# A change to a kernel

A Trainium2 kernel in Tile for eight cores. Each change is traced through the code before it is run; then its result is given, and at the end why.

## The inputs

From the reference program:

~~~python
kernel_name = 'mk_recurrent_d1_jaxref_r8_0623eb'
~~~

The reference program's inputs, by name, type and shape, before any split over the cores:

~~~text
L0_attn_hidden_states: bfloat16 [8, 512, 128]
L0_attn_Wq: bfloat16 [128, 128]
L0_attn_bq: bfloat16 [128]
L0_attn_Wk: bfloat16 [128, 128]
L0_attn_bk: bfloat16 [128]
L0_attn_Wv: bfloat16 [128, 128]
L0_attn_bv: bfloat16 [128]
L0_attn_Wo: bfloat16 [128, 128]
L0_attn_bo: bfloat16 [128]
L0_attn_lambda_q1: bfloat16 [16]
L0_attn_lambda_k1: bfloat16 [16]
L0_attn_lambda_q2: bfloat16 [16]
L0_attn_lambda_k2: bfloat16 [16]
L0_attn_ln_w: bfloat16 [128]
L0_attn_ln_b: bfloat16 [128]
L0_ffn_W1: bfloat16 [8, 128, 512]
L0_ffn_b1: bfloat16 [8, 512]
L0_ffn_W2: bfloat16 [8, 512, 128]
L0_ffn_b2: bfloat16 [8, 128]
~~~

## The kernel

This version passes the check below.

~~~python
import numpy as np
import concourse.bass as bass
import concourse.tile as tile
from concourse import mybir
from concourse.replica_groups import get_cc_xor_peer_info
from concourse.masks import make_identity, make_upper_triangular
_N = 8
F32 = mybir.dt.float32
BF = mybir.dt.bfloat16
ALU = mybir.AluOpType
ACT = mybir.ActivationFunctionType
AX = mybir.AxisListType
ET = mybir.EngineType
F16 = mybir.dt.float16
I32 = mybir.dt.int32
def input_shard_spec():
    return {"L0_attn_hidden_states": (("core_a", "core_b", "hbm"), None, None)}
class _Plan:
    LAT = {"PE": 200, "DVE": 130, "ACT": 145, "POOL": 110, "SP": 2300}
    def __init__(self, tokens):
        self.ops, self.tokens, self.ready = [], dict(tokens), {}
    def avail(self, key, t):
        self.ready[key] = t
    def op(self, eng, dur, fn, r=(), w=(), alloc=None, boost=0, lift=0, after=""):
        r = r.split() if isinstance(r, str) else list(r)
        w = w.split() if isinstance(w, str) else list(w)
        alts = list(zip(eng, dur)) if isinstance(eng, tuple) else [(eng, dur)]
        self.ops.append(dict(eng=alts[0][0], dur=alts[0][1], alts=alts, fn=fn, r=r, w=w, alloc=alloc, boost=boost, lift=lift, after=after.split(), id=len(self.ops)))
    def lat(self, p, eng):
        if p["eng"] == eng == "PE":
            return 0
        return self.LAT[p["eng"]] + (45 if eng == "PE" else 0)
    def run(self, t0):
        ops, n = self.ops, len(self.ops)
        preds = [set() for _ in range(n)]
        lastw, readers, users = {}, {}, {}
        soft, tail = set(), {}
        for o in ops:
            i = o["id"]
            for k in o["after"]:
                if k in tail:
                    preds[i].add(tail[k])
                    soft.add((tail[k], i))
                tail[k] = i
            for k in o["r"] + o["w"]:
                if k in lastw:
                    preds[i].add(lastw[k])
                users.setdefault(k, []).append(i)
            for k in o["w"]:
                preds[i].update(readers.get(k, ()))
                lastw[k] = i
                readers[k] = []
            for k in o["r"]:
                readers.setdefault(k, []).append(i)
            preds[i].discard(i)
        succs = [[] for _ in range(n)]
        for i in range(n):
            for p in preds[i]:
                succs[p].append(i)
        level = [0.0] * n
        for i in reversed(range(n)):
            o = ops[i]
            best = 0
            for s in succs[i]:
                best = max(best, level[s] + (0 if (i, s) in soft else self.lat(o, ops[s]["eng"])))
            level[i] = best + o["dur"] + o["boost"]
        holders = {}
        for o in ops:
            if o["alloc"]:
                holders[o["id"]] = (o["alloc"][0], set(users[o["alloc"][1]]))
        free = {k: [0.0] * v for k, v in self.tokens.items()}
        engt = dict(t0)
        end, left, order = [None] * n, set(range(n)), []
        pend = {}
        while left:
            best = None
            for i in left:
                o = ops[i]
                if any(end[p] is None for p in preds[i]):
                    continue
                if o["alloc"] and not free[o["alloc"][0]]:
                    continue
                pick = None
                for eng, dur in o["alts"]:
                    t = max([engt[eng]] + [self.ready.get(k, 0) for k in o["r"]] + [end[p] + (0 if (p, i) in soft else self.lat(ops[p], eng)) for p in preds[i]])
                    if o["alloc"]:
                        t = max(t, min(free[o["alloc"][0]]))
                    cost = t + dur + (500 if eng == "ACT" and 7000 < t < 24800 else 0)
                    if pick is None or cost < pick[3]:
                        pick = (t, eng, dur, cost)
                key = (pick[0], -level[i] - o["lift"], i)
                if best is None or key < best[0]:
                    best = (key, i, pick)
            _, i, (t, eng, dur, _) = best
            o = ops[i]
            o["eng"], o["dur"] = eng, dur
            end[i] = t + o["dur"]
            engt[o["eng"]] = end[i]
            left.discard(i)
            order.append((t, len(order), i))
            if o["alloc"]:
                f = free[o["alloc"][0]]
                f.remove(min(f))
                pend[i] = holders[i]
            for a in list(pend):
                tok, us = pend[a]
                if not (us & left):
                    free[tok].append(max(end[u] + self.LAT[ops[u]["eng"]] * (ops[u]["eng"] != "PE") for u in us))
                    del pend[a]
        LG = []
        for t, _, i in order:
            n0 = int(self.nc.get_next_instruction_name()[2:])
            ops[i]["fn"](ops[i]["eng"]) if len(ops[i]["alts"]) > 1 else ops[i]["fn"]()
            n1 = int(self.nc.get_next_instruction_name()[2:])
            LG.append("%d %d %s %d %d %s" % (n0, n1, ops[i]["eng"], round(t), ops[i]["dur"], "+".join(ops[i]["w"])))
        print("\n".join("OPMAP " + q for q in LG))
def kernel(tc, ins, outs):
    nc = tc.nc
    x_d = ins["L0_attn_hidden_states"]
    out_d = outs[0]
    V, S, G, T, SY = nc.vector, nc.scalar, nc.gpsimd, nc.tensor, nc.sync
    from contextlib import ExitStack
    with ExitStack() as es:
        cst = es.enter_context(tc.sbuf_pool(name="cst", bufs=1))
        pss = es.enter_context(tc.psum_pool(name="pss", bufs=3))
        psm = es.enter_context(tc.psum_pool(name="psm", bufs=5))
        def ct(shape, dt, name):
            return cst.tile(shape, dt, name=name)
        es.enter_context(tc.manual_schedule(engines={ET.PE, ET.Activation, ET.DVE, ET.Pool, ET.SP}))
        W, cols = {}, {}
        def colload(eng, nm):
            cols[nm] = ct([128, 1], BF, nm)
            eng.dma_start(out=cols[nm][:], in_=ins["L0_attn_" + nm][:].rearrange("(p o) -> p o", o=1))
        def wload(eng, nm):
            W[nm] = ct([128, 128], BF, nm)
            eng.dma_start(out=W[nm][:], in_=ins["L0_attn_" + nm][:, :])
        x = ct([128, 4, 128], BF, "x")
        SY.dma_start(out=x[:], in_=x_d[:, :, :].flatten().rearrange("(p t d) -> p t d", p=128, t=4))
        wload(S, "Wk")
        S.preload_act_table_set("natural_log_exp_and_others")
        wload(SY, "Wq")
        colload(SY, "bk")
        colload(SY, "bq")
        wload(SY, "Wv")
        bvb = ct([128, 128], BF, "bvb")
        SY.dma_start(out=bvb[:], in_=ins["L0_attn_bv"][:].rearrange("(o d) -> o d", o=1).broadcast_to([128, 128]))
        b1 = ct([128, 8, 4], BF, "b1")
        SY.dma_start(out=b1[:], in_=ins["L0_ffn_b1"][:, :].rearrange("e (p j) -> p e j", p=128))
        w1 = ct([128, 8, 512], BF, "w1")
        w2 = ct([128, 8, 4, 128], BF, "w2")
        b2T = ct([128, 8], BF, "b2T")
        bo = ct([1, 128], BF, "bo")
        SY.dma_start(out=w1[:, 0:4], in_=ins["L0_ffn_W1"][0:4, :, :].rearrange("e d f -> d e f"))
        SY.dma_start(out=b2T[:], in_=ins["L0_ffn_b2"][:, :].rearrange("e d -> d e"))
        SY.dma_start(out=w2[:, 0:2], in_=ins["L0_ffn_W2"][0:2, :, :].rearrange("e (p j) d -> p e j d", p=128))
        wload(SY, "Wo")
        colload(SY, "ln_w")
        colload(SY, "ln_b")
        SY.dma_start(out=bo[:], in_=ins["L0_attn_bo"][:].rearrange("(o d) -> o d", o=1))
        lam4 = ct([128, 4, 16], BF, "lam4")
        zt = ct([128, 512], BF, "zt")
        V.memset(zt[:], 0.0)
        ident = ct([128, 128], BF, "ident")
        make_identity(nc, ident[:])
        pii = ct([128, 1], I32, "pii")
        G.iota(pii[:], pattern=[[0, 1]], base=0, channel_multiplier=1)
        thr = ct([128, 33], F32, "thr")
        G.iota(thr[:], pattern=[[1, 33]], base=-16, channel_multiplier=0, allow_small_or_imprecise_dtypes=True)
        iota8 = ct([128, 8], F32, "iota8")
        G.iota(iota8[:], pattern=[[1, 8]], base=0, channel_multiplier=0, allow_small_or_imprecise_dtypes=True)
        for i, nm in enumerate(["lambda_q1", "lambda_q2", "lambda_k1", "lambda_k2"]):
            G.dma_start(out=lam4[:, i, :], in_=ins["L0_attn_" + nm][:].rearrange("(o d) -> o d", o=1).broadcast_to([128, 16]))
        tri = ct([128, 128], BF, "tri")
        iotaS = ct([128, 512], F16, "iotaS")
        va = ct([128, 4, 4, 32], BF, "va")
        Bx = ct([1, 11], F32, "Bx")
        xs = ct([128, 1024], BF, "xs")
        ysb = [ct([128, 512], BF, f"ysb{i}") for i in range(4)]
        km = ct([128, 8, 512], BF, "km")
        lnv = ct([128, 4], F32, "lnv")
        mhalf = ct([128, 4], F32, "mhalf")
        V.memset(mhalf[:], -0.5)
        epsc = ct([128, 1], F32, "epsc")
        V.memset(epsc[:], 1e-5)
        onesb = ct([128, 128], BF, "onesb")
        V.memset(onesb[:], 1.0)
        z33 = ct([128, 33], F32, "z33")
        V.memset(z33[:], 0.0)
        cum = ct([128, 33], BF, "cum")
        V.memset(cum[:, 0:1], 0.0)
        V.memset(km[:, 2:8, :], 0.0)
        B = {}
        def bank(pool, tag, shape, dt=F32):
            t = pool.tile([128, 512 if dt == F32 else 1024], dt, name=tag, tag=tag)
            names = "abc"[:len(shape) - 1]
            v = t[:, 0:int(np.prod(shape[1:]))]
            return v if len(shape) == 2 else v.rearrange("p (" + " ".join(names) + ") -> p " + " ".join(names), **dict(zip(names[1:], shape[2:])))
        def mm(name, shape, dt=F32):
            B[name] = bank(psm, "m", shape, dt)
        P = _Plan({"m": 5, "ps": 3})
        op = P.op
        for k, t in dict(x=2400, Wk=2700, Wq=3000, bk=3200, bq=3600, Wv=4100, bvb=4500, b1=5200, w1a=6700, b2T=7100, w2a=8000,
                         Wo=8200, lnw=8300, lnb=8400, bo=8500, lam=4800, cI=1200, cP=1500).items():
            P.avail(k, t)
        for i in range(9):
            def warm(i=i):
                if i == 0:
                    mm("wu", [128, 512])
                T.matmul(B["wu"][:], zt[:, 0:128], zt[:], start=True, stop=True, skip_group_check=True)
            op("PE", 427, warm, "", "wu", alloc=("m", "wu") if i == 0 else None)
        op("POOL", 60, lambda: G.tensor_scalar(thr[:, 2:17], thr[:, 2:17], -1.0, 1.0 - 2.0 ** -24, ALU.add, ALU.mult), "", "thr", boost=9000)
        op("POOL", 30, lambda: G.memset(thr[:, 0:2], -1e30), "", "thr", boost=9000)
        op("POOL", 30, lambda: G.memset(thr[:, 32:33], 1e30), "", "thr", boost=9000)
        op("POOL", 530, lambda: make_upper_triangular(nc, tri[:], val=1.0, diag=False), "", "cT", boost=3000)
        op("POOL", 500, lambda: G.iota(iotaS[:], pattern=[[1, 512]], base=0, channel_multiplier=0, allow_small_or_imprecise_dtypes=True), "", "cS", boost=2000)
        op("POOL", 455, lambda: G.memset(va[:], 0.0), "", "c2")
        op("POOL", 60, lambda: G.memset(va[:, :, :, 16:17], 1.0), "", "c2")
        op("POOL", 30, lambda: G.memset(Bx[:, 10:11], 512.0), "", "c2")
        op("POOL", 30, lambda: G.memset(Bx[:, 0:1], 0.0), "", "c2")
        op("POOL", 455, lambda: G.memset(xs[:, 512:1024], 0.0), "", "c4")
        for i in range(4):
            op("POOL", 455, lambda i=i: G.memset(ysb[i][:], 0.0), "", f"ysb{i}")
        st = ct([128, 4, 6], F32, "st")
        mv = ct([128, 4, 2], F32, "mv")
        rstd = ct([128, 4], F32, "rstd")
        xn = ct([128, 4, 128], BF, "xn")
        xnT = ct([128, 512], BF, "xnT")
        qT = ct([128, 512], BF, "qT")
        kT = ct([128, 512], BF, "kT")
        bqf = ct([128, 2], F32, "bqf")
        hidx = ct([128, 1], F32, "hidx")
        hm = ct([128, 8], F32, "hm")
        pi2 = ct([128, 1], I32, "pi2")
        def cp(eng, out, in_):
            S.copy(out, in_) if eng == "ACT" else V.tensor_copy(out, in_)
        def cpb(eng, out, in_, bias):
            if eng == "ACT":
                S.activation(out, in_, ACT.Identity, bias=bias)
            else:
                V.tensor_scalar(out, in_, bias, None, ALU.add)
        def hs(hf):
            return slice(256 * hf, 256 * hf + 256)
        for hf in range(2):
            sl = slice(2 * hf, 2 * hf + 2)
            for t in (2 * hf, 2 * hf + 1):
                op("DVE", 202, lambda t=t: V.bn_stats(st[:, t, :], x[:, t, :]), "x", f"st{t}")
                op("DVE", 75, lambda t=t: V.bn_aggr(mv[:, t, :], st[:, t, :]), f"st{t}", f"mv{t}")
            op("ACT", 188, lambda sl=sl: S.activation(lnv[:, sl], mv[:, sl, 1], ACT.Ln, bias=epsc[:]), f"mv{2*hf} mv{2*hf+1}", f"lnv{hf}", boost=2000)
            op("ACT", 95, lambda sl=sl: S.activation(rstd[:, sl], lnv[:, sl], ACT.Exp, scale=-0.5), f"lnv{hf}", f"rstd{hf}", boost=2000)
            if hf == 1:
                op("ACT", 1283, lambda: S.preload_act_table_set("exp_and_others"), "rstd0 rstd1", "tab", boost=20000)
            for tt in range(2):
                t = 2 * hf + tt
                op("DVE", 223, lambda t=t: V.tensor_scalar(xn[:, t, :], x[:, t, :], mv[:, t, 0:1], rstd[:, t:t + 1], ALU.subtract, ALU.mult), f"x mv{t} rstd{hf}", f"xn{t}")
                def tr(t=t, tt=tt, hf=hf):
                    if tt == 0:
                        mm(f"pt{hf}", [128, 2, 128], BF)
                    T.transpose(B[f"pt{hf}"][:, tt, :], xn[:, t, :], ident[:])
                op("PE", 107, tr, f"xn{t} cI", f"pt{hf}", alloc=("m", f"pt{hf}") if tt == 0 else None)
            op(("DVE", "ACT") , (198, 264), lambda eng, hf=hf: cp(eng, xnT[:, hs(hf)], B[f"pt{hf}"][:].rearrange("p a b -> p (a b)")), f"pt{hf}", f"xnT{hf}")
            def pkq(nm, w, hf=hf):
                mm(f"{nm}{hf}", [128, 256])
                T.matmul(B[f"{nm}{hf}"][:], W[w][:], xnT[:, hs(hf)], start=True, stop=True)
            op("PE", 107, lambda f=pkq: f("pk", "Wk"), f"xnT{hf} Wk", f"pk{hf}", alloc=("m", f"pk{hf}"))
            op("PE", 107, lambda f=pkq: f("pq", "Wq"), f"xnT{hf} Wq", f"pq{hf}", alloc=("m", f"pq{hf}"))
            if hf == 0:
                op("DVE", 69, lambda: V.tensor_copy(bqf[:, 1:2], cols["bk"][:]), "bk", "bkf")
                op("DVE", 69, lambda: V.tensor_copy(bqf[:, 0:1], cols["bq"][:]), "bq", "bqf")
                op("DVE", 70, lambda: V.tensor_single_scalar(pi2[:], pii[:], 4, ALU.arith_shift_right), "cP", "pi2")
                op("DVE", 70, lambda: V.tensor_copy(hidx[:], pi2[:]), "pi2", "hidx")
                op("DVE", 133, lambda: V.tensor_scalar(hm[:], iota8[:], hidx[:], None, ALU.is_equal), "hidx cP", "hm")
            op(("DVE", "ACT"), (392, 358), lambda eng, hf=hf: cpb(eng, kT[:, hs(hf)], B[f"pk{hf}"][:], bqf[:, 1:2]), f"pk{hf} bkf", f"kT{hf}")
            op("ACT", 358, lambda hf=hf: cpb("ACT", qT[:, hs(hf)], B[f"pq{hf}"][:], bqf[:, 0:1]), f"pq{hf} bqf", f"qT{hf}", boost=2000 * (hf == 0))
            for h in range(2):
                op("DVE", 196, lambda h=h, hf=hf: V.tensor_scalar(km[:, h, hs(hf)], kT[:, hs(hf)], hm[:, h:h + 1], None, ALU.mult), f"kT{hf} hm", f"km{h}_{hf}", boost=6000)
        for h in range(2, 8):
            op("SP", 400, lambda h=h: SY.dma_start(out=km[16 * h:16 * h + 16, h, :], in_=kT[16 * h:16 * h + 16, :]), "kT0 kT1", f"km{h}_0 km{h}_1", boost=8000)
        op("SP", 400, lambda: SY.dma_start(out=w2[:, 2:4], in_=ins["L0_ffn_W2"][2:4, :, :].rearrange("e (p j) d -> p e j d", p=128)), "", "w2c spq")
        op("SP", 400, lambda: SY.dma_start(out=w1[:, 4:8], in_=ins["L0_ffn_W1"][4:8, :, :].rearrange("e d f -> d e f")), "", "w1b spq")
        op("SP", 400, lambda: SY.dma_start(out=w2[:, 4:8], in_=ins["L0_ffn_W2"][4:8, :, :].rearrange("e (p j) d -> p e j d", p=128)), "", "w2b spq")
        lp = ct([128, 2, 16], F32, "lp")
        ls = ct([128, 2], F32, "ls")
        le = ct([128, 2], F32, "le")
        nlam = ct([128, 1], F32, "nlam")
        wvd = ct([128, 64], BF, "wvd")
        bvd = ct([128, 64], F32, "bvd")
        op("POOL", 202, lambda: G.tensor_tensor(lp[:], lam4[:, 0:2, :], lam4[:, 2:4, :], ALU.mult), "lam", "lp", boost=3000)
        op("DVE", 102, lambda: V.tensor_reduce(ls[:], lp[:], axis=AX.X, op=ALU.add), "lp", "ls", boost=3000)
        op("ACT", 95, lambda: S.activation(le[:], ls[:], ACT.Exp), "ls", "le", boost=3000)
        op("DVE", 73, lambda: V.scalar_tensor_tensor(nlam[:], le[:, 1:2], -0.8, le[:, 0:1], ALU.add, ALU.subtract), "le", "nlam", boost=3000)
        op("DVE", 130, lambda: V.scalar_tensor_tensor(wvd[:], W["Wv"][:, 64:128], nlam[:], W["Wv"][:, 0:64], ALU.mult, ALU.add), "nlam Wv", "wvd", boost=3000)
        op("DVE", 130, lambda: V.scalar_tensor_tensor(bvd[:], bvb[:, 64:128], nlam[:], bvb[:, 0:64], ALU.mult, ALU.add), "nlam bvb", "bvd", boost=3000)
        def pvals():
            mm("pv", [128, 4, 64])
            for t in range(4):
                T.matmul(B["pv"][:, t, :], xnT[:, t * 128:(t + 1) * 128], wvd[:], start=True, stop=True, skip_group_check=True)
        op("PE", 114, pvals, "xnT0 xnT1 wvd P8", "pv", alloc=("m", "pv"), boost=3000, lift=30000)
        op("DVE", 335, lambda: V.tensor_tensor(va[:, :, :, 0:16], B["pv"][:].rearrange("p t (h d) -> p t h d", h=4),
                                               bvd[:].rearrange("p (h d) -> p h d", h=4).unsqueeze(1).to_broadcast([128, 4, 4, 16]), ALU.add), "pv bvd c2", "va", boost=3000, lift=30000)
        chunks = [(hf, h, kp) for kp in range(2) for hf in range(2) for h in range(2)]
        chunks += [(hf, h, kp) for hf in range(2) for h in range(2, 4) for kp in range(2)]
        chunks += [(hf, h, kp) for hf in range(2) for kp in range(2) for h in range(4, 8)]
        pst, Pt, OT, OX = {}, {}, {}, {}
        at = ct([128, 4, 8, 16], BF, "at")
        rec = ct([128, 4, 8], F32, "rec")
        OTs = ct([128, 4, 256], BF, "OTs")
        sel = ident[:].rearrange("p (g c) -> p g c", g=4)[:, :, 0:17]
        def qk(i, k2):
            hf, h, kp = chunks[i]
            if k2 == 0:
                pst[i] = pss.tile([128, 2, 256], F32, name="ps", tag="ps")
            kt = 2 * kp + k2
            T.matmul(pst[i][:, k2, :], km[:, h, kt * 128:(kt + 1) * 128], qT[:, hs(hf)], start=True, stop=True, skip_group_check=True)
        def ex(i):
            Pt[i] = ct([128, 2, 256], BF, f"P{i}")
            S.activation(Pt[i][:], pst[i][:], ACT.Exp, scale=0.25)
        def pvb(hf, st_, kps):
            if 0 in kps:
                OT[hf, st_] = bank(psm, "m", [128, 256])
            for kp in kps:
                for k2 in range(2):
                    for g in range(4):
                        T.matmul(OT[hf, st_][32 * g:32 * g + 32, :], va[:, 2 * kp + k2, g, :], Pt[chunks.index((hf, 4 * st_ + g, kp))][:, k2, :],
                                 start=(kp == 0 and k2 == 0), stop=(kp == 1 and k2 == 1), skip_group_check=True, tile_position=(0, 32 * g))
        def oxt(hf, st_):
            OX[hf, st_] = bank(psm, "m", [128, 2, 4, 17])
            for qt in range(2):
                T.matmul(OX[hf, st_][:, qt, :, :], OTs[:, 2 * hf + st_, qt * 128:(qt + 1) * 128], sel, start=True, stop=True, skip_group_check=True)
        def onorm(hf, st_):
            r = rec[:, 2 * hf:2 * hf + 2, 4 * st_:4 * st_ + 4]
            V.tensor_tensor(at[:, 2 * hf:2 * hf + 2, 4 * st_:4 * st_ + 4, :], OX[hf, st_][:, :, :, 0:16], r.unsqueeze(3).to_broadcast([128, 2, 4, 16]), ALU.mult)
        LF = [30000, 8000]
        for i, (hf, h, kp) in enumerate(chunks):
            for k2 in range(2):
                op("PE", 131, lambda i=i, k2=k2: qk(i, k2), f"km{h}_{kp} qT{hf}", f"ps{i}", alloc=("ps", f"ps{i}") if k2 == 0 else None, after="qk")
            op("ACT", 478, lambda i=i: ex(i), f"ps{i}", f"P{i}", after="ex")
            for hf_, s_ in [(0, 0), (1, 0), (0, 1), (1, 1)]:
                mine_ = [j for j, c in enumerate(chunks) if c[0] == hf_ and c[1] // 4 == s_]
                last = (hf_, s_) == (1, 1)
                if i == mine_[-1] or (last and i == mine_[3]):
                    kps = [0, 1] if not last else ([1] if i == mine_[-1] else [0])
                    rd = " ".join(f"P{j}" for j in mine_ if chunks[j][2] in kps)
                    op("PE", 212 + 262 * len(kps), lambda a=hf_, b=s_, c=tuple(kps): pvb(a, b, c), rd + " va", f"OT{hf_}{s_}", alloc=("m", f"OT{hf_}{s_}") if 0 in kps else None, lift=30000 * ((hf_, s_) != (1, 1)))
                    if i == mine_[-1]:
                        op(("DVE", "ACT"), (330, 264), lambda eng, a=hf_, b=s_: cp(eng, OTs[:, 2 * a + b, :], OT[a, b]), f"OT{hf_}{s_}", f"OTs{hf_}{s_}", lift=LF[hf_ * s_])
                        op("PE", 90, lambda a=hf_, b=s_: oxt(a, b), f"OTs{hf_}{s_} cI", f"OX{hf_}{s_}", alloc=("m", f"OX{hf_}{s_}"), lift=LF[hf_ * s_])
                        op("DVE", 115, lambda a=hf_, b=s_: V.reciprocal(rec[:, 2 * a:2 * a + 2, 4 * b:4 * b + 4], OX[a, b][:, :, :, 16]), f"OX{hf_}{s_}", f"rec{hf_}{s_}", lift=LF[hf_ * s_])
                        op("DVE", 200, lambda a=hf_, b=s_: onorm(a, b), f"OX{hf_}{s_} rec{hf_}{s_}", f"at{hf_}{s_}", lift=LF[hf_ * s_])
        sa, sx, rr, ve = (ct([128, 4], F32, nm) for nm in ["sa", "sx", "rr", "ve"])
        OH = ct([128, 8, 4], BF, "OH")
        GE = ct([128, 33, 4], BF, "GE")
        R9 = ct([128, 9, 4], F32, "R9")
        mva, rsa = "mv0 mv1 mv2 mv3", "rstd0 rstd1"
        for dur, fn, r, w in [
            (142, lambda: G.tensor_tensor(sa[:], x[:, :, 0], x[:, :, 1], ALU.add), "x", "sa"),
            (142, lambda: G.tensor_tensor(sa[:], sa[:], mv[:, :, 0], ALU.subtract), mva, "sa"),
            (142, lambda: G.tensor_tensor(sa[:], sa[:], mv[:, :, 0], ALU.subtract), mva, "sa"),
            (140, lambda: G.tensor_single_scalar(ve[:], mv[:, :, 1], 1e-5, ALU.add), mva, "ve"),
            (142, lambda: G.tensor_tensor(rr[:], rstd[:], rstd[:], ALU.mult), rsa, "rr"),
            (142, lambda: G.tensor_tensor(sx[:], sa[:], rstd[:], ALU.mult), rsa + " sa", "sx"),
            (142, lambda: G.tensor_tensor(rr[:], rr[:], ve[:], ALU.mult), "ve", "rr"),
            (175, lambda: G.tensor_scalar(rr[:], rr[:], -0.5, 1.5, ALU.mult, ALU.add), "", "rr"),
            (142, lambda: G.tensor_tensor(sx[:], sx[:], rr[:], ALU.mult), "rr", "sx"),
        ]:
            op("POOL", dur, fn, r, w, boost=9000)
        op("DVE", 200, lambda: V.tensor_tensor(GE[:], sx[:].unsqueeze(1).to_broadcast([128, 33, 4]), thr[:].unsqueeze(2).to_broadcast([128, 33, 4]), ALU.is_ge), "sx thr", "GE", boost=4000)
        win = GE[:, 0:9, :].rearrange("p b t -> p (b t)")
        win = bass.AP(win.tensor, win.offset, [list(win.ap[0]), [1, 36], [32, 4]])
        op("DVE", 210, lambda: V.tensor_reduce(R9[:].rearrange("p b t -> p (b t)"), win, axis=AX.X, op=ALU.add), "GE", "R9", boost=4000)
        op("DVE", 102, lambda: V.tensor_tensor(OH[:], R9[:, 0:8, :], R9[:, 1:9, :], ALU.subtract), "R9", "OH", boost=4000)
        pos = ct([128, 4], F32, "pos")
        pp = ct([128, 8, 4], F32, "pp")
        cnt = ct([1, 9], F32, "cnt")
        ints = ct([1, 18], I32, "ints")
        perm = ct([128, 4, 512], BF, "perm")
        oh = OH[:].rearrange("p b t -> p (b t)")
        op("DVE", 116, lambda: V.tensor_tensor_scan(cum[:, 1:33], oh, z33[:, 0:32], 0.0, ALU.add, ALU.add), "OH", "cum", boost=4000)
        def counts():
            mm("pc", [128, 72])
            T.matmul(B["pc"][:, 0:32], tri[:], oh, start=True, stop=False, skip_group_check=True)
            T.matmul(B["pc"][:, 0:32], onesb[:], cum[:, 0:32], start=False, stop=True, skip_group_check=True)
            T.matmul(B["pc"][:, 36:69], onesb[:], cum[:], start=True, stop=True, skip_group_check=True)
        op("PE", 90, counts, "OH cum cT", "pc", alloc=("m", "pc"), boost=4000)
        op("DVE", 102, lambda: V.tensor_tensor(pp[:].rearrange("p b t -> p (b t)"), B["pc"][:, 0:32], oh, ALU.mult), "pc OH", "pp", boost=4000)
        op("DVE", 102, lambda: V.tensor_reduce(pos[:], pp[:].rearrange("p b t -> p t b"), axis=AX.X, op=ALU.add), "pp", "pos", boost=4000)
        op("DVE", 70, lambda: V.tensor_copy(Bx[:, 1:10], B["pc"][0:1, 36:69:4]), "pc c2", "Bx", boost=6000)
        op("POOL", 159, lambda: G.tensor_tensor(cnt[:], Bx[:, 2:11], Bx[:, 0:9], ALU.subtract), "Bx", "cnt", boost=6000)
        op("POOL", 195, lambda: G.tensor_single_scalar(ints[:, 0:9], cnt[:], 1.0, ALU.max), "cnt", "intc", boost=6000)
        op("POOL", 131, lambda: G.tensor_copy(ints[:, 9:18], Bx[:, 0:9]), "Bx", "ints", boost=3000)
        for t in range(4):
            op("DVE", 263, lambda t=t: V.tensor_scalar(perm[:, t, :], iotaS[:], pos[:, t:t + 1], None, ALU.is_equal), "pos cS", f"perm{t}", boost=4000)
            def pxs(t=t):
                if t == 0:
                    mm("px", [128, 512])
                T.matmul(B["px"][:], xn[:, t, :], perm[:, t, :], start=(t == 0), stop=(t == 3))
            op("PE", 220, pxs, f"xn{t} perm{t}", "px", alloc=("m", "px") if t == 0 else None, boost=4000)
        op(("DVE", "ACT"), (598, 480), lambda eng: cp(eng, xs[:, 0:512], B["px"][:]), "px c4", "xs", boost=4000)
        regs = {}
        why = "range bounds are prefix sums of counts of 512 tokens"
        def loadc(eng):
            _, c = nc.values_load_multi_w_load_instructions(ints[0:1, 0:9], engines=[eng], min_val=1, max_val=512, skip_runtime_bounds_check_because=why)
            regs[eng] = list(c)
        def loads_():
            _, s = nc.values_load_multi_w_load_instructions(ints[0:1, 11:18], engines=[ET.Pool], min_val=0, max_val=512, skip_runtime_bounds_check_because=why)
            regs["s"] = [0, 0] + list(s)
        op("PE", 330, lambda: loadc(ET.PE), "intc", "rPE", boost=6000)
        op("DVE", 330, lambda: loadc(ET.DVE), "intc", "rDVE", boost=6000)
        b1f = ct([128, 8, 4], F32, "b1f")
        b2h = ct([128, 8], F32, "b2h")
        op("POOL", 140, lambda: G.tensor_copy(b1f[:], b1[:]), "b1", "b1f")
        op("POOL", 140, lambda: G.tensor_single_scalar(b2h[:], b2T[:], 0.5, ALU.mult), "b2T", "b2h")
        op("POOL", 310, loads_, "ints", "rP")
        xe, hT = {0: xs, 1: xs}, {}
        yAB = [ct([128, 1024], BF, "yA"), ct([128, 1024], BF, "yB")]
        nest = [266, 348, 114, 40, 10, 10, 40, 114, 82]
        for e in range(2, 9):
            def cpx(e=e):
                xe[e] = ct([128, 512], BF, f"xe{e}")
                G.tensor_copy(xe[e][:], xs[:, bass.ds(regs["s"][e], 512)])
            op("POOL", 550, cpx, "xs rP c4", f"xe{e}")
        for e in range(9):
            pr, vr = T.shape_register(e % 4), V.shape_register(e % 4)
            half = "a" if e % 8 < 4 else "b"
            n = nest[e]
            hT[e] = ct([128, 4, 512], BF, f"hT{e}")
            op("PE", 100, lambda e=e, pr=pr: T.move_shape([pr], [[(1, regs[ET.PE][e])]]), "rPE", f"pr{e%4}")
            op("DVE", 60, lambda e=e, vr=vr: V.move_shape([vr], [[(1, regs[ET.DVE][e])]]), "rDVE", f"vr{e%4}")
            for j in range(4):
                def w1m(e=e, j=j, pr=pr):
                    mm(f"ph{e}_{j}", [128, 512])
                    T.matmul(B[f"ph{e}_{j}"][:].shape_from_register(pr), w1[:, e % 8, j:512:4], xe[e][:, 0:512].shape_from_register(pr), start=True, stop=True)
                op("PE", max(30, n * 0.47), w1m, ("xs " if e < 2 else f"xe{e} ") + f"w1{half} pr{e%4}", f"ph{e}_{j}", alloc=("m", f"ph{e}_{j}"), lift=20000)
                op("DVE", 138 + n * 1.04, lambda e=e, j=j, vr=vr: V.tensor_scalar(hT[e][:, j, :].shape_from_register(vr), B[f"ph{e}_{j}"][:].shape_from_register(vr), b1f[:, e % 8, j:j + 1], 0.0, ALU.add, ALU.max),
                   f"ph{e}_{j} vr{e%4} b1f", f"hT{e}_{j}")
            for j in range(4):
                def w2m(e=e, j=j, pr=pr):
                    if j == 0:
                        mm(f"py{e}", [128, 512])
                    T.matmul(B[f"py{e}"][:].shape_from_register(pr), w2[:, e % 8, j, :], hT[e][:, j, :].shape_from_register(pr), start=(j == 0), stop=(j == 3))
                op("PE", max(30, n * 0.47), w2m, f"hT{e}_{j} w2{'c' if e in (2, 3) else half} pr{e%4}", f"py{e}", alloc=("m", f"py{e}") if j == 0 else None, lift=20000)
            op("DVE", 138 + n * 1.04, lambda e=e, vr=vr: V.tensor_scalar(ysb[e % 4][:].shape_from_register(vr), B[f"py{e}"][:].shape_from_register(vr), 0.5, b2h[:, e % 8:e % 8 + 1], ALU.mult, ALU.add),
               f"py{e} vr{e%4} b2h", f"ysb{e%4}", boost=(8 - e) * 1100)
            if e < 2:
                op("POOL", 550, lambda e=e: G.tensor_copy(yAB[e % 2][:, 0:512], ysb[e % 4][:]), f"ysb{e%4}", f"y{e%2}")
            else:
                op("POOL", 550, lambda e=e: G.tensor_copy(yAB[e % 2][:, bass.ds(regs["s"][e], 512)], ysb[e % 4][:]), f"ysb{e%4} rP", f"y{e%2}")
        permT = ct([128, 4, 512], BF, "permT")
        th = ct([128, 4, 128], F32, "th")
        for t in range(4):
            op("SP", 1200, lambda t=t: SY.dma_start_transpose(out=permT[:, :, t * 128:(t + 1) * 128], in_=perm[:, t, :]), f"perm{t} spq", f"permT{t}")
        gs = ct([128, 4, 128], BF, "gs")
        for sp in range(2):
            for s in (2 * sp, 2 * sp + 1):
                def ys(s=s, sp=sp):
                    if s % 2 == 0:
                        mm(f"pz{sp}", [128, 2, 128])
                    for f in range(2):
                        T.matmul(B[f"pz{sp}"][:, s % 2, :], yAB[f][:, s * 128:(s + 1) * 128], ident[:], start=(s % 2 == 0 and f == 0), stop=(f == 1), skip_group_check=True)
                op("PE", 112, ys, "y0 y1 cI", f"pz{sp}", alloc=("m", f"pz{sp}") if s % 2 == 0 else None, lift=60000)
            op("ACT", 263, lambda sp=sp: S.activation(th[:, 2 * sp:2 * sp + 2, :], B[f"pz{sp}"], ACT.Tanh, scale=0.5), f"pz{sp}", f"th{sp}", lift=60000)
            op("DVE", 335, lambda sp=sp: V.scalar_tensor_tensor(gs[:, 2 * sp:2 * sp + 2, :], th[:, 2 * sp:2 * sp + 2, :], 1.0, B[f"pz{sp}"], ALU.add, ALU.mult), f"th{sp} pz{sp}", f"gs{sp}", lift=60000)
        for th_ in range(2):
            for s in range(4):
                def us(s=s, th_=th_):
                    if s == 0:
                        mm(f"pu{th_}", [128, 2, 128])
                    for t in range(2):
                        T.matmul(B[f"pu{th_}"][:, t, :], permT[:, s, (2 * th_ + t) * 128:(2 * th_ + t + 1) * 128], gs[:, s, :], start=(s == 0 and t == 0), stop=(s == 3), skip_group_check=True)
                op("PE", 132, us, f"gs{s//2} permT{2*th_} permT{2*th_+1}", f"pu{th_}", alloc=("m", f"pu{th_}") if s == 0 else None, lift=60000)
        lnwf = ct([128, 1], F32, "lnwf")
        wo1 = ct([128, 128], BF, "wo1")
        cen = ct([128, 128], BF, "cen")
        woe = ct([128, 128], BF, "woe")
        lbb = ct([128, 128], BF, "lbb")
        boe = ct([128, 128], F32, "boe")
        half1 = ct([1, 128], BF, "half1")
        op("POOL", 60, lambda: G.memset(half1[:], 0.5), "", "h1")
        op("DVE", 70, lambda: V.tensor_single_scalar(lnwf[:], cols["ln_w"][:], 0.1, ALU.mult), "lnw", "lnwf")
        op("POOL", 200, lambda: G.tensor_single_scalar(cen[:], ident[:], -1.0 / 128.0, ALU.add), "cI", "cen")
        op("POOL", 700, lambda: G.tensor_scalar(wo1[:], W["Wo"][:], lnwf[:], None, ALU.mult), "lnwf Wo", "wo1")
        op("POOL", 700, lambda: G.tensor_scalar(lbb[:], cols["ln_b"][:].to_broadcast([128, 128]), 0.1, None, ALU.mult), "lnb", "lbb")
        def wom():
            mm("pwo", [128, 2, 128])
            T.matmul(B["pwo"][:, 0, :], cen[:], wo1[:], start=True, stop=True, skip_group_check=True)
            T.matmul(B["pwo"][:, 1, :], lbb[:], W["Wo"][:], start=False, stop=False, skip_group_check=True)
            T.matmul(B["pwo"][:, 1, :], half1[:], bo[:], start=False, stop=True, skip_group_check=True)
        op("PE", 230, wom, "cen wo1 lbb Wo bo h1 P12", "pwo", alloc=("m", "pwo"), boost=3000, lift=30000)
        op("DVE", 198, lambda: V.tensor_copy(woe[:], B["pwo"][:, 0, :]), "pwo", "woe", boost=3000, lift=10000)
        op("DVE", 198, lambda: V.tensor_copy(boe[:], B["pwo"][:, 1, :]), "pwo", "boe", boost=3000, lift=10000)
        st2 = ct([128, 4, 6], F32, "st2")
        mv2 = ct([128, 4, 2], F32, "mv2")
        rs2 = ct([128, 4], F32, "rs2")
        aT = ct([128, 4, 128], BF, "aT")
        s0 = ct([128, 4, 128], F32, "s0")
        mines = [ct([128, 2, 128], BF, "mine0"), ct([128, 2, 128], BF, "mine1")]
        everys = [ct([128, 8, 256], BF, "every0"), ct([128, 8, 256], BF, "every1")]
        ov = out_d[:, :, :].rearrange("r (p t) d -> p r t d", p=128)
        for hf in range(2):
            sl = slice(2 * hf, 2 * hf + 2)
            ts = (2 * hf, 2 * hf + 1)
            def atr(t, hf=hf):
                if t % 2 == 0:
                    mm(f"pa{hf}", [128, 2, 128], BF)
                T.transpose(B[f"pa{hf}"][:, t % 2, :], at[:, t, :, :].rearrange("p h d -> p (h d)"), ident[:])
            for t in ts:
                op("PE", 107, lambda t=t, f=atr: f(t), f"at{hf}0 at{hf}1 cI", f"pa{hf}", alloc=("m", f"pa{hf}") if t % 2 == 0 else None, lift=LF[hf])
            for t in ts:
                op("DVE", 202, lambda t=t: V.bn_stats(st2[:, t, :], at[:, t, :, :].rearrange("p h d -> p (h d)")), f"at{hf}0 at{hf}1", f"s2{t}", lift=LF[hf] + 1000)
            op(("DVE", "ACT"), (198, 264), lambda eng, hf=hf, sl=sl: cp(eng, aT[:, sl, :], B[f"pa{hf}"][:]), f"pa{hf}", f"aT{hf}", lift=LF[hf])
            for t in ts:
                op("DVE", 75, lambda t=t: V.bn_aggr(mv2[:, t, :], st2[:, t, :]), f"s2{t}", f"mw{t}", lift=LF[hf] + 1000)
            op("POOL", 140, lambda sl=sl: G.tensor_single_scalar(rs2[:, sl], mv2[:, sl, 1], 1e-5, ALU.add), f"mw{ts[0]} mw{ts[1]}", f"re{hf}", lift=LF[hf])
            op("POOL", 664, lambda sl=sl: G.tensor_tensor(rs2[:, sl], rs2[:, sl], mhalf[:, sl], ALU.pow), f"re{hf}", f"rw{hf}", lift=LF[hf])
            def wmm(hf=hf, ts=ts):
                mm(f"psr{hf}", [128, 2, 128])
                for t in ts:
                    T.matmul(B[f"psr{hf}"][:, t % 2, :], aT[:, t, :], woe[:], start=True, stop=True, skip_group_check=True)
            op("PE", 214, wmm, f"aT{hf} woe", f"psr{hf}", alloc=("m", f"psr{hf}"), lift=LF[hf])
            for t in ts:
                op("DVE", 263, lambda t=t, hf=hf: V.scalar_tensor_tensor(s0[:, t, :], B[f"psr{hf}"][:, t % 2, :], rs2[:, t:t + 1], boe[:], ALU.mult, ALU.add), f"psr{hf} rw{hf} boe", f"s0{t}", lift=LF[hf])
        for hf in range(2):
            sl = slice(2 * hf, 2 * hf + 2)
            op("DVE", 335, lambda sl=sl, hf=hf: V.tensor_tensor(s0[:, sl, :], s0[:, sl, :], B[f"pu{hf}"][:], ALU.mult), f"s0{2*hf} s0{2*hf+1} pu{hf}", f"sg{hf}", lift=60000 * (1 - hf))
            op("DVE", 335, lambda sl=sl, hf=hf: V.tensor_tensor(mines[hf][:], s0[:, sl, :], x[:, sl, :], ALU.add), f"sg{hf} x", f"mine{hf}", lift=60000 * (1 - hf))
        P.nc = nc
        P.run({"PE": 400, "DVE": 2000, "ACT": 2200, "POOL": 3300, "SP": 6500})
        with tc.collective(replica_groups=[list(range(8))], shared_outs=[everys[0][:], everys[1][:]], sems=2) as cc:
            for hf in range(2):
                recv, mine, every = cc.sems[hf], mines[hf], everys[hf]
                for arm in tc.SwitchCoreId([ET.Pool, ET.SP], n=128):
                    rank = arm.logical % 8
                    if rank == 0:
                        if hf == 0:
                            cc.wait_entry_barrier(synchronizes=[])
                            for h2 in range(2):
                                SY.dma_start(out=ov[:, 0, 2 * h2:2 * h2 + 2, :], in_=mines[h2][:])
                        tot = 0
                        for r in range(1, 8):
                            m = get_cc_xor_peer_info(arm.logical ^ r, r, node_id_4=arm.node_id_4).peer_dma_mask
                            tot += bin(m).count("1")
                        cc.wait_inc(recv, tot, acquire=[every[:]])
                        SY.dma_start(out=ov[:, 1:8, 2 * hf:2 * hf + 2, :], in_=every[:, 1:8, :].rearrange("p r (t d) -> p r t d", t=2))
                    else:
                        pi = get_cc_xor_peer_info(arm.logical, rank, node_id_4=arm.node_id_4)
                        cc.remote_dma(every[:, rank, :], mine[:].rearrange("p t d -> p (t d)"), remote_sem=recv,
                                      pid=pi.peer_pid, routing_id=pi.peer_routing_id, dma_engine_mask=pi.peer_dma_mask)
~~~

## The check

Each version is built for the chip and then run in the instruction-level simulator with its race detector on. The run must end, and the outputs must be finite and agree with the reference within bounds. A version can fail by a data race, a semaphore race, a deadlock, NaN or inf, wrong values, a read of memory that it has not written, or a refusal by the build. The simulator fills memory that was never written with NaN and refuses most reads of bytes that still belong to an earlier tile. Tile gives a tile its slot at its first write; tiles of one tag take their slots in the order in which the code first writes them, while other ready work may be reordered; a deadlock over slots is found when the kernel is built.

## Change 1, to the kernel above

~~~diff
--- before.py
+++ after.py
@@ -346,6 +346,19 @@
                         op("PE", 90, lambda a=hf_, b=s_: oxt(a, b), f"OTs{hf_}{s_} cI", f"OX{hf_}{s_}", alloc=("m", f"OX{hf_}{s_}"), lift=LF[hf_ * s_])
                         op("DVE", 115, lambda a=hf_, b=s_: V.reciprocal(rec[:, 2 * a:2 * a + 2, 4 * b:4 * b + 4], OX[a, b][:, :, :, 16]), f"OX{hf_}{s_}", f"rec{hf_}{s_}", lift=LF[hf_ * s_])
                         op("DVE", 200, lambda a=hf_, b=s_: onorm(a, b), f"OX{hf_}{s_} rec{hf_}{s_}", f"at{hf_}{s_}", lift=LF[hf_ * s_])
+        okm = ct([128, 2, 4, 8], BF, "okm")
+        okj = ct([1, 64], F32, "okj")
+        tot = ct([1, 1], F32, "tot")
+        for hf_, s_ in [(0, 0), (1, 0), (0, 1), (1, 1)]:
+            for c, cmp in enumerate((ALU.is_ge, ALU.is_le)):
+                def okf(a=hf_, b=s_, c=c, cmp=cmp):
+                    G.tensor_single_scalar(okm[:, c, 2 * a:2 * a + 2, 4 * b:4 * b + 4], rec[:, 2 * a:2 * a + 2, 4 * b:4 * b + 4], (1e-30, 1e30)[c], cmp)
+                op("POOL", 150, okf, f"rec{hf_}{s_}", f"ok{hf_}{s_}{c}")
+        def okc():
+            mm("pok", [128, 64])
+            T.matmul(B["pok"][0:1, :], onesb[:, 0:1], okm[:].rearrange("p c t h -> p (c t h)"), start=True, stop=True)
+        op("PE", 40, okc, " ".join(f"ok{a}{b}{c}" for a in range(2) for b in range(2) for c in range(2)), "pok", alloc=("m", "pok"))
+        op("ACT", 190, lambda: S.activation(okj[:], B["pok"][0:1, :], ACT.Copy, accum_out=tot[:]), "pok", "tot")
         sa, sx, rr, ve = (ct([128, 4], F32, nm) for nm in ["sa", "sx", "rr", "ve"])
         OH = ct([128, 8, 4], BF, "OH")
         GE = ct([128, 33, 4], BF, "GE")
@@ -422,7 +435,7 @@
             pr, vr = T.shape_register(e % 4), V.shape_register(e % 4)
             half = "a" if e % 8 < 4 else "b"
             n = nest[e]
-            hT[e] = ct([128, 4, 512], BF, f"hT{e}")
+            hT[e] = hT[e - 4] if e > 3 else ct([128, 4, 512], BF, f"hT{e}")
             op("PE", 100, lambda e=e, pr=pr: T.move_shape([pr], [[(1, regs[ET.PE][e])]]), "rPE", f"pr{e%4}")
             op("DVE", 60, lambda e=e, vr=vr: V.move_shape([vr], [[(1, regs[ET.DVE][e])]]), "rDVE", f"vr{e%4}")
             for j in range(4):
@@ -431,7 +444,7 @@
                     T.matmul(B[f"ph{e}_{j}"][:].shape_from_register(pr), w1[:, e % 8, j:512:4], xe[e][:, 0:512].shape_from_register(pr), start=True, stop=True)
                 op("PE", max(30, n * 0.47), w1m, ("xs " if e < 2 else f"xe{e} ") + f"w1{half} pr{e%4}", f"ph{e}_{j}", alloc=("m", f"ph{e}_{j}"), lift=20000)
                 op("DVE", 138 + n * 1.04, lambda e=e, j=j, vr=vr: V.tensor_scalar(hT[e][:, j, :].shape_from_register(vr), B[f"ph{e}_{j}"][:].shape_from_register(vr), b1f[:, e % 8, j:j + 1], 0.0, ALU.add, ALU.max),
-                   f"ph{e}_{j} vr{e%4} b1f", f"hT{e}_{j}")
+                   f"ph{e}_{j} vr{e%4} b1f", f"hT{e}_{j}" + (f" hT{e-4}_{j}" if e > 3 else ""))
             for j in range(4):
                 def w2m(e=e, j=j, pr=pr):
                     if j == 0:
@@ -446,8 +459,16 @@
                 op("POOL", 550, lambda e=e: G.tensor_copy(yAB[e % 2][:, bass.ds(regs["s"][e], 512)], ysb[e % 4][:]), f"ysb{e%4} rP", f"y{e%2}")
         permT = ct([128, 4, 512], BF, "permT")
         th = ct([128, 4, 128], F32, "th")
-        for t in range(4):
-            op("SP", 1200, lambda t=t: SY.dma_start_transpose(out=permT[:, :, t * 128:(t + 1) * 128], in_=perm[:, t, :]), f"perm{t} spq", f"permT{t}")
+        for sp in range(2):
+            for k in range(8):
+                def ptr(sp=sp, k=k):
+                    if k == 0:
+                        mm(f"ppt{sp}", [128, 2, 512], BF)
+                    s, t = 2 * sp + k // 4, k % 4
+                    T.transpose(B[f"ppt{sp}"][:, k // 4, t * 128:(t + 1) * 128], perm[:, t, s * 128:(s + 1) * 128], ident[:])
+                op("PE", 60, ptr, f"perm{k%4} cI hT{7+sp}_0", f"ppt{sp}", alloc=("m", f"ppt{sp}") if k == 0 else None, lift=15000)
+            for q in range(2):
+                op("ACT", 478, lambda sp=sp, q=q: S.copy(permT[:, 2 * sp + q, :], B[f"ppt{sp}"][:, q, :]), f"ppt{sp}", f"permT{2*sp+q}")
         gs = ct([128, 4, 128], BF, "gs")
         for sp in range(2):
             for s in (2 * sp, 2 * sp + 1):
@@ -466,7 +487,7 @@
                         mm(f"pu{th_}", [128, 2, 128])
                     for t in range(2):
                         T.matmul(B[f"pu{th_}"][:, t, :], permT[:, s, (2 * th_ + t) * 128:(2 * th_ + t + 1) * 128], gs[:, s, :], start=(s == 0 and t == 0), stop=(s == 3), skip_group_check=True)
-                op("PE", 132, us, f"gs{s//2} permT{2*th_} permT{2*th_+1}", f"pu{th_}", alloc=("m", f"pu{th_}") if s == 0 else None, lift=60000)
+                op("PE", 132, us, f"gs{s//2} permT{s}", f"pu{th_}", alloc=("m", f"pu{th_}") if s == 0 else None, lift=60000)
         lnwf = ct([128, 1], F32, "lnwf")
         wo1 = ct([128, 128], BF, "wo1")
         cen = ct([128, 128], BF, "cen")
@@ -522,9 +543,72 @@
             sl = slice(2 * hf, 2 * hf + 2)
             op("DVE", 335, lambda sl=sl, hf=hf: V.tensor_tensor(s0[:, sl, :], s0[:, sl, :], B[f"pu{hf}"][:], ALU.mult), f"s0{2*hf} s0{2*hf+1} pu{hf}", f"sg{hf}", lift=60000 * (1 - hf))
             op("DVE", 335, lambda sl=sl, hf=hf: V.tensor_tensor(mines[hf][:], s0[:, sl, :], x[:, sl, :], ALU.add), f"sg{hf} x", f"mine{hf}", lift=60000 * (1 - hf))
-        P.nc = nc
-        P.run({"PE": 400, "DVE": 2000, "ACT": 2200, "POOL": 3300, "SP": 6500})
         with tc.collective(replica_groups=[list(range(8))], shared_outs=[everys[0][:], everys[1][:]], sems=2) as cc:
+            P.nc = nc; P.run({"PE": 400, "DVE": 2000, "ACT": 2200, "POOL": 3300, "SP": 6500})
+            full = int(np.float32(128 * 64).view(np.int32))
+            rv = nc.values_load(tot[0:1, 0:1].bitcast(I32), engines=[ET.PE, ET.Activation, ET.Pool], min_val=0, max_val=full,
+                                skip_runtime_bounds_check_because="the bits of a float that counts ones among 8192 flags")
+            with tc.If(rv < full):
+                gS = ct([128, 4, 128], F32, "gS")
+                for hf in range(2):
+                    S.copy(gS[:, 2 * hf:2 * hf + 2, :], B[f"pu{hf}"][:])
+                scs = ct([128, 16, 512], F32, "scs")
+                md = ct([128, 16, 256], F32, "md")
+                mx = ct([128, 16], F32, "mx")
+                mone = ct([128, 8], F32, "mone")
+                G.memset(mone[:], -1.0)
+                Pq = [ct([128, 512], BF, f"Pq{i}") for i in range(2)]
+                PT = [ct([128, 4, 128], BF, f"PT{i}") for i in range(2)]
+                oS = ct([128, 8, 32], F32, "oS")
+                def scores(t, h):
+                    sc = bank(pss, "ps", [128, 512])
+                    T.matmul(sc, qT[:, t * 128:(t + 1) * 128], km[:, h, :], start=True, stop=True)
+                    return sc
+                for tp in range(2):
+                    for n in range(16):
+                        S.activation(scs[:, n, :], scores(2 * tp + n // 8, n % 8), ACT.Copy, scale=0.25)
+                    for w in (256, 128, 64, 32, 16, 8, 4, 2, 1):
+                        lo, hi = scs[:, :, 0:w], scs[:, :, w:2 * w]
+                        G.tensor_tensor(md[:, :, 0:w], lo, hi, ALU.subtract)
+                        G.tensor_single_scalar(md[:, :, 0:w], md[:, :, 0:w], 0.0, ALU.max)
+                        G.tensor_tensor(lo, md[:, :, 0:w], hi, ALU.add)
+                    G.tensor_single_scalar(mx[:], scs[:, :, 0], -1.0, ALU.mult)
+                    for n in range(16):
+                        t, h, p = 2 * tp + n // 8, n % 8, n % 2
+                        S.activation(Pq[p][:], scores(t, h), ACT.Exp, bias=mx[:, n:n + 1], scale=0.25)
+                        pt = bank(psm, "m", [128, 4, 128], BF)
+                        for kt in range(4):
+                            T.transpose(pt[:, kt, :], Pq[p][:, kt * 128:(kt + 1) * 128], ident[:])
+                        S.copy(PT[p][:], pt)
+                        o = bank(psm, "m", [128, 32])
+                        for kt in range(4):
+                            T.matmul(o, PT[p][:, kt, :], va[:, kt, h % 4, :], start=(kt == 0), stop=(kt == 3))
+                        S.copy(oS[:, h, :], o)
+                        if h == 7:
+                            G.tensor_tensor(rec[:, t, :], oS[:, :, 16], mone[:], ALU.pow)
+                            G.tensor_tensor(at[:, t, :, :], oS[:, :, 0:16], rec[:, t, :].unsqueeze(2).to_broadcast([128, 8, 16]), ALU.mult)
+                dev = ct([128, 4, 128], F32, "dev")
+                sq = ct([128, 128], F32, "sq")
+                rows = at[:].rearrange("p t h d -> p t (h d)")
+                for t in range(4):
+                    S.activation(sq[:], rows[:, t, :], ACT.Copy, scale=1.0 / 128.0, accum_out=mv2[:, t, 0:1])
+                G.tensor_tensor(dev[:], rows, mv2[:, :, 0:1].to_broadcast([128, 4, 128]), ALU.subtract)
+                for t in range(4):
+                    S.activation(sq[:], dev[:, t, :], ACT.Square, scale=128.0 ** -0.5, accum_out=mv2[:, t, 1:2])
+                G.tensor_single_scalar(rs2[:], mv2[:, :, 1], 1e-5, ALU.add)
+                G.tensor_tensor(rs2[:], rs2[:], mhalf[:], ALU.pow)
+                for t in range(4):
+                    pt = bank(psm, "m", [128, 128], BF)
+                    T.transpose(pt, rows[:, t, :], ident[:])
+                    S.copy(aT[:, t, :], pt)
+                    o = bank(psm, "m", [128, 128])
+                    T.matmul(o, aT[:, t, :], woe[:], start=True, stop=True)
+                    S.activation(dev[:, t, :], o, ACT.Copy, scale=rs2[:, t:t + 1])
+                G.tensor_tensor(dev[:], dev[:], boe[:].unsqueeze(1).to_broadcast([128, 4, 128]), ALU.add)
+                G.tensor_tensor(dev[:], dev[:], gS[:], ALU.mult)
+                G.tensor_tensor(dev[:], dev[:], x[:], ALU.add)
+                for hf in range(2):
+                    S.copy(mines[hf][:], dev[:, 2 * hf:2 * hf + 2, :])
             for hf in range(2):
                 recv, mine, every = cc.sems[hf], mines[hf], everys[hf]
                 for arm in tc.SwitchCoreId([ET.Pool, ET.SP], n=128):
~~~

### Trace

1. Hunks in order.
 (a) New `okm`, `okj`, `tot`: eight Pool compares of `rec`, a ones-matmul into tag "m" tile `pok`, and an ACT sum into `tot`.
 (b) `hT[e]` aliases `hT[e-4]` for e > 3, and the writer's keys gain `hT{e-4}_{j}`.
 (c) The DMA transposes of `perm` become PE transposes into `ppt0/1` (tag "m") plus ACT copies into `permT`.
 (d) `us` reads key `permT{s}`.
 (e) `P.run` moves inside `tc.collective`; a `values_load` of `tot` and a `tc.If` on PE, ACT and Pool follow. The branch recomputes attention, with new tiles `gS, scs, md, mx, mone, Pq, PT, oS, dev, sq`.

2. Flags. The write is `okm[:, c, 2 * a:2 * a + 2, 4 * b:4 * b + 4]`. With a, b, c each 0 or 1, the eight writes cover 2×4×8 = 64 columns exactly once. Is any read before its writer? `okc` lists `ok{a}{b}{c}` for all eight, the names the writers use, and each writer reads `rec{hf_}{s_}`, set by the DVE reciprocal. `onesb` is memset before the plan. Operands are SBUF on Pool, which the Trainium skill's PSUM page requires, and the matmul writes one row of 64 fp32, inside one bank. Every column holds at most 128, so the ACT sum reaches 8192 exactly.

3. The comparison value is `int(np.float32(128 * 64).view(np.int32))`, the bits of 8192.0, or 0x46000000. Non-negative floats order like their bits, so `rv < full` is true exactly when a flag fails. By the compares alone, a NaN in `rec` fails both and selects the branch.

4. Name `tot`: does the later `tot = 0` spoil the tile? The lambda for key "tot" is called inside `P.run`, and `values_load(tot[0:1, 0:1]...)` follows directly. Both precede the rank loop that rebinds the name. Other late-bound names (`th`, `gs`, `at`, `rec`, `mv2`) are not rebound before `P.run`.

5. Aliasing of `hT`. First trip: `hT[4]` is `hT[0]`, and the DVE write for e=4, j=0 has keys `hT4_0 hT0_0`. The reader of `hT0_0` is `w2m` of e=0, j=0, so `preds[i].update(readers.get(k, ()))` places it before the write. Middle trip: e=6 writes `hT6_j hT2_j`, after e=2's readers. Last: e=8 writes `hT8_j hT4_j` after e=4's `w2m`, which itself follows the e=4 write. Emission order is therefore right on `hT0`'s bytes, and Tile derives the write-after-read wait from it. Each expert reads the columns given by its own count register, the columns its own DVE op wrote.

6. Can the alias block tokens? Deadlock would need five "m" tokens held by `ph4`-like tiles while `py0` has none. `ph4` needs `xe4`, after the Pool copies of `xe2` and `xe3` (550 each). `hT0_0` is ready after one DVE op of about 415. A `ph1` tile can take the first freed token, since its start needs 130 against 175 for `py0`. At the next free token both tie on time, and `py0` carries the ysb0 boost of 8800 plus the longer chain, so `py0` goes first. No held set closes a cycle on these numbers.

7. PE transposes. Old meaning: `permT[p, s, t*128+j] = perm[j, t, s*128+p]`. New: `T.transpose(B[...][:, k // 4, t*128...], perm[:, t, s*128...], ident[:])`, with s = 2sp + k//4 and t = k%4. First trip k=0, sp=0: s=0, t=0. Middle k=5: s=1, t=1. Last k=7, sp=1: s=3, t=3. The copies put `ppt{sp}[:, q, :]` in `permT[:, 2sp+q, :]`, the same array. The tile is 2×512 bf16 = 2048 bytes, one bank; runs are 128 long and start on 256-byte multiples, so the two-slot pairing of bf16 transposes that the Trainium skill's PSUM page describes is harmless. The shared key `ppt{sp}` chains k=0, which allocates, through k=7, and both ACT copies read that key afterwards, so no PE write meets an ACT read in the bank.

8. `us` for s reads only `permT[:, s, ...]`, so `permT{s}` is the right key; the old pair was per t. The removed DMA transposes carried no other wait that these readers need.

9. Branch legality. It uses only `S`, `G` and `T`, the three engines that load `rv`. Pool touches `scs, md, mx, mone, oS, rec, at, mv2, rs2, mhalf, dev, boe, gS, x`, all SBUF; PSUM is evacuated by ACT. `scores` gives 128×512 fp32, one bank. The tree gives max(lo-hi, 0)+hi for w=256 down to 1, ending in column 0. `va[:, kt, h % 4, :]` matches the g index in `pvb`, and column 16 holds ones. `pow` with -1 inverts it. Every new tile is written before it is read, `mone` by its memset.

10. Does `gS` read a tile whose slot was reused? `B["pu0"]` and `B["pu1"]` are the last long-lived "m" tiles, and the later read extends their lifetime. That leaves three slots for the branch's `pt` and `o` tiles. A late `pok` or `psr1` would take one or two more before the branch, within the three. The full emitted order is not printed, so this stays a residual risk.

11. Space. Old tiles come to about 150,000 bytes per partition. Five `hT` tiles leave (20,480), and about 60,000 arrive, led by `scs` (32,768) and `md` (16,384). The total of roughly 190,000 is well below 208 KiB.

12. Moving `P.run` inside the collective touches `everys` nowhere, so early readiness of that buffer is harmless. The rank loop's waits and increments are unchanged. `mines` is written by DVE and possibly by ACT in the branch, before the DMAs in program order; Tile tracks both.

13. Forecast: no fault is certain. For ordinary inputs the reciprocals lie within 1e-30 to 1e30 and the branch is skipped. The riskiest new access is the aliased `hT` write, closed by `f" hT{e-4}_{j}"`. What remains is slot pressure from the extended `pu` tiles, or a builder rule on the branch. A pass is expected.

Verdict before the run: it passes the check (chance of passing: 75 in 100).

### Result

The version passed the check.

## Why change 1 passed

A near version failed with a data race:

~~~text
   bass_rust.RaceCondition: Serialization hazard on a cycle of cores: each core sends the next a remote DMA, all can be in flight at once, and on each core one crossbar transpose can be in flight together with the DMA that arrives and the one it sends.
   core 0 > core 1: I-239 (complete once core 1's semaphore $255 >= 12); core 1's transpose I-557 (complete once core 1's semaphore $104 >= 64)
   core 1 > core 0: I-239 (complete once core 0's semaphore $255 >= 14); core 0's transpose I-557 (complete once core 0's semaphore $104 >= 64)
~~~

From that version to this one (the hunks that bear on the fault; 2 others are left out):

~~~diff
--- before.py
+++ after.py
@@ -455,6 +460,14 @@
         permT = ct([128, 4, 512], BF, "permT")
         th = ct([128, 4, 128], F32, "th")
-        for t in range(4):
-            op("SP", 1200, lambda t=t: SY.dma_start_transpose(out=permT[:, :, t * 128:(t + 1) * 128], in_=perm[:, t, :]), f"perm{t} spq", f"permT{t}")
+        for sp in range(2):
+            for k in range(8):
+                def ptr(sp=sp, k=k):
+                    if k == 0:
+                        mm(f"ppt{sp}", [128, 2, 512], BF)
+                    s, t = 2 * sp + k // 4, k % 4
+                    T.transpose(B[f"ppt{sp}"][:, k // 4, t * 128:(t + 1) * 128], perm[:, t, s * 128:(s + 1) * 128], ident[:])
+                op("PE", 60, ptr, f"perm{k%4} cI hT{7+sp}_0", f"ppt{sp}", alloc=("m", f"ppt{sp}") if k == 0 else None, lift=15000)
+            for q in range(2):
+                op("ACT", 478, lambda sp=sp, q=q: S.copy(permT[:, 2 * sp + q, :], B[f"ppt{sp}"][:, q, :]), f"ppt{sp}", f"permT{2*sp+q}")
         gs = ct([128, 4, 128], BF, "gs")
         for sp in range(2):
@@ -475,5 +488,5 @@
                     for t in range(2):
                         T.matmul(B[f"pu{th_}"][:, t, :], permT[:, s, (2 * th_ + t) * 128:(2 * th_ + t + 1) * 128], gs[:, s, :], start=(s == 0 and t == 0), stop=(s == 3), skip_group_check=True)
-                op("PE", 132, us, f"gs{s//2} permT{2*th_} permT{2*th_+1}", f"pu{th_}", alloc=("m", f"pu{th_}") if s == 0 else None, lift=60000)
+                op("PE", 132, us, f"gs{s//2} permT{s}", f"pu{th_}", alloc=("m", f"pu{th_}") if s == 0 else None, lift=60000)
         lnwf = ct([128, 1], F32, "lnwf")
         wo1 = ct([128, 128], BF, "wo1")
~~~

The easiest place to break was `P.run` moving inside `with tc.collective`: the collective now opens before the whole plan is emitted. The near version kept `SY.dma_start_transpose` for `permT`; its hunk for the move is not printed, but the numbers in the message (the remote I-239 before the transpose I-557) fit the same move. The detector rejected it: I-239 from core 0 to core 1 and from core 1 to core 0 can be in flight together while crossbar transpose I-557 runs on each core.

The rule is in the message and in the Trainium skill's page on debugging hangs: a cycle of cores whose remote writes, semaphore-only ones included, overlap a crossbar transpose on each core. I-239 is likely a readiness signal sent when the collective opens. A send of `mines` is unlikely, since the arm for rank 0 has no `cc.remote_dma`, yet the message has core 0 sending I-239; the message does not name the line.

This version does the work with `T.transpose(B[f"ppt{sp}"]...` and `S.copy(permT[:, 2 * sp + q, :], ...)`. No crossbar transpose remains, so no such cycle can form. `us` correctly waits on `permT{s}`, because each ACT copy fills one s for all t. In the starting kernel the DMA transposes stood in a plan run before the collective opened, which likely kept them ahead of its remote traffic.

On a chip. No chip run of this version is shown, and a pass in the simulator leaves that open.

The trace in hindsight. The forecast was right, but the deciding risk was missed. Steps 7 and 8 showed the PE transposes give the same `permT` under the right keys. Neither they nor step 12 asked about crossbar transposes beside remote writes; step 12 closed the move of `P.run` through `everys`, the rank loop's waits and `mines` alone. Recounted: 64 columns × 128 = 8192; 138 + 266 × 1.04 ≈ 415; 8 × 1100 = 8800; about 192,000 of about 212,800 bytes. Step 6 argued from timing where the keys settle it: the `move_shape` of e=4 writes `pr0`, which every `w2m` of e=0 reads, so no `ph4` tile can hold a token before `py0` has its own. Step 10 rested on an unprinted emission order, and step 13 on ordinary inputs skipping the branch. The pass settles that the build finds no slot deadlock; values computed inside the branch are not shown by this run if it was skipped.

To carry over. When work containing crossbar DMA transposes is moved inside an open collective, check whether the collective's remote writes, semaphore-only ones included, can be in flight beside them on a cycle of cores; data dependences of the payload sends alone do not answer that.
